# A change to a kernel

A Trainium2 kernel in raw Bass. Each change is traced through the code before it is run; then its result is given, and at the end why.

## The inputs

From the reference program:

~~~python
kernel_name = 'mk_conv_preact_d2_conv_nchw384_r4_25cd39'
_drawn_inputs = setup_inputs
def setup_inputs(seed: int=0):
    np.random.seed(seed)
    _w = jnp.asarray
    def _rec_inputs():
        import jax
        import jax.numpy as jnp
        _gk = jax.random.key(seed)
        x = -0.0002221 + 1 * jax.random.normal(jax.random.fold_in(_gk, 1), (16, 96, 16, 16), jnp.float32)
        return x
    x = _rec_inputs()
    def _L0_conv_setup():
        import jax, jax.numpy as jnp
        import numpy as np
        from jax import lax
        NUM_HEADS = 8
        EPS = 1e-12
        def _l2norm(t):
            n = jnp.sqrt(jnp.sum(t * t, axis=-1, keepdims=True))
            return t / jnp.maximum(n, EPS)
        key = jax.random.key(seed)
        k1, k2, k3, k4 = jax.random.split(key, 4)
        b, c, h, w = (16, 96, 16, 16)
        x = jax.random.normal(k1, (b, c, h, w), dtype=jnp.float32)
        w_qkv = jax.random.normal(k2, (3 * c, c), dtype=jnp.float32) * (1.0 / np.sqrt(c))
        w_dw = jax.random.normal(k3, (3 * c, 1, 3, 3), dtype=jnp.float32) * (1.0 / 3.0)
        w_proj = jax.random.normal(k4, (c, c), dtype=jnp.float32) * (1.0 / np.sqrt(c))
        temperature = jnp.ones((1, NUM_HEADS, 1, 1), dtype=jnp.float32)
        return {'x': x, 'w_qkv': w_qkv, 'w_dw': w_dw, 'w_proj': w_proj, 'temperature': temperature}
    _L0_conv_all = _L0_conv_setup()
    _L0_conv_in = {k: v for k, v in _L0_conv_all.items() if k in ('w_qkv', 'w_dw', 'w_proj', 'temperature')}
    del _L0_conv_all
    def _L1_conv_setup():
        import jax, jax.numpy as jnp
        import numpy as np
        B, C, H, W = (32, 96, 28, 28)
        E, HID, K = (4, 96, 2)
        key = jax.random.key(seed)
        ks = jax.random.split(key, 5)
        x = jax.random.normal(ks[0], (B, C, H, W), jnp.float32)
        gate_w = jax.random.normal(ks[1], (C, E), jnp.float32) * 0.02
        gate_b = jnp.zeros((E,), jnp.float32)
        w1 = jax.random.normal(ks[2], (E, HID, C), jnp.float32) * 0.02
        b1 = jnp.zeros((E, HID), jnp.float32)
        w2 = jax.random.normal(ks[3], (E, C, HID), jnp.float32) * 0.02
        b2 = jnp.zeros((E, C), jnp.float32)
        return {'x': x, 'gate_w': gate_w, 'gate_b': gate_b, 'w1': w1, 'b1': b1, 'w2': w2, 'b2': b2}
    _L1_conv_all = _L1_conv_setup()
    _L1_conv_in = {k: v for k, v in _L1_conv_all.items() if k in ('gate_w', 'gate_b', 'w1', 'b1', 'w2', 'b2')}
    del _L1_conv_all
    return {'x': x, 'L0_conv_w_qkv': _L0_conv_in['w_qkv'], 'L0_conv_w_dw': _L0_conv_in['w_dw'], 'L0_conv_w_proj': _L0_conv_in['w_proj'], 'L0_conv_temperature': _L0_conv_in['temperature'], 'L1_conv_gate_w': _L1_conv_in['gate_w'], 'L1_conv_gate_b': _L1_conv_in['gate_b'], 'L1_conv_w1': _L1_conv_in['w1'], 'L1_conv_b1': _L1_conv_in['b1'], 'L1_conv_w2': _L1_conv_in['w2'], 'L1_conv_b2': _L1_conv_in['b2']}
def setup_inputs(seed=0):
    import zlib
    import numpy as np
    out = dict(_drawn_inputs(seed))
    spreads = {'L0_conv_temperature': (1.0, 0.6),
     'L1_conv_gate_b': (0.0, 0.8),
     'L1_conv_b1': (0.0, 0.335),
     'L1_conv_b2': (0.0, 0.1)}
    factors = {'L1_conv_gate_w': 8.0}
    for name, (base, spread) in spreads.items():
        noise = np.random.default_rng([zlib.crc32(name.encode()), seed]).standard_normal(out[name].shape)
        drawn = base * np.exp(spread * noise) if base else spread * noise
        out[name] = jnp.asarray(drawn.astype(out[name].dtype))
    for name, factor in factors.items():
        out[name] = (out[name] * factor).astype(out[name].dtype)
    return out
~~~

## The kernel

This version passes the check below. Parts that the changes do not touch are left out, as marked.

~~~python
from contextlib import ExitStack
import concourse.bass as bass
from concourse import mybir
ALU = mybir.AluOpType
ACT = mybir.ActivationFunctionType
AX = mybir.AxisListType
F32 = mybir.dt.float32
F16 = mybir.dt.float16
BF16 = mybir.dt.bfloat16
B, C, H, W = 16, 96, 16, 16
HW = H * W
PAIRS = B // 2
T = 2 * HW
TILES = T // 128
TAPS = 9
HEADS = 8
D = C // HEADS
GROUP = C // 32
EXPERTS = 4
ED = EXPERTS * C
MT = ED // 128
QK = 2 * C
GN_EPS = 1e-5
L2_EPS = 1e-12
X_SCALE = 16.0
W_SCALE = 16.0
TINY = 1e-20
TOP_DIFF = 14
URANK = 6
U = 2 * URANK
VP = W + 1
VROWS = 2 * H + 1
PACKS = 6
CONSTS = [("ident", 128), ("avg", C), ("dev", C), ("head", C), ("slot", D), ("tri", 16),
          ("sel", 2), ("part", 3)]
CONST_AT = {}
# ... lines 37 to 40 left out
CONST_W = _at
def build(nc, x, w_qkv, w_dw, w_proj, temperature, gate_w, gate_b, w1, b1, w2, b2, consts, out):
    ctx = ExitStack()
    with ctx:
        def sb(name, shape, dt=F32):
            return ctx.enter_context(nc.sbuf_tensor(name, shape, dt))
        def sem(name):
            return ctx.enter_context(nc.semaphore(name))
        cst = sb("cst", [128, CONST_W])
        def const(name, parts):
            a, b = CONST_AT[name]
            return cst[0:parts, a:b]
# ... lines 53 to 86 left out
        w1_hi = sb("w1_hi", [C, MT, 128], F16)
        w1_lo = sb("w1_lo", [C, MT, 128], F16)
        w2T = sb("w2T", [128, MT, C])
        x_sb = sb("x_sb", [C, PAIRS, T])
        stats = sb("stats", [C, 4, 6])
        mv = sb("mv", [C, 4, 2])
        dev2 = sb("dev2", [C, 4])
# ... lines 94 to 97 left out
        xs = [sb(f"xs{p}", [C, T]) for p in range(2)]
        grid = [3, 2, H + 2, W]
        x_a = [sb(f"x_a{p}", [128, *grid], F16) for p in range(2)]
        x_b = [sb(f"x_b{p}", [128, *grid], F16) for p in range(2)]
        x_c = [sb(f"x_c{p}", [C, *grid[1:]], F16) for p in range(2)]
        x_lo = [sb(f"x_lo{p}", [C, *grid], F16) for p in range(2)]
# ... lines 104 to 123 left out
        mix_sb = sb("mix_sb", [C, 2, C])
# ... lines 125 to 129 left out
        NT = PAIRS * TILES
# ... lines 131 to 168 left out
        bank = [ctx.enter_context(nc.psum_tensor(f"bank{n}", [128, 512], F32)) for n in range(8)]
# ... lines 170 to 172 left out
        small_ps = bank[4]
# ... lines 174 to 176 left out
        MEAN, DEVI, VAR, MIX, LOGIT = 0, 4, 8, 16, 16 + QK
        SQ, RK = QK, QK + 4
# ... lines 179 to 181 left out
        in_x = [sem(f"in_x{i}") for i in range(2)]
        in_rest = sem("in_rest")
        ones_set = sem("ones_set")
        pads_set = sem("pads_set")
# ... lines 186 to 194 left out
        temp_ready = sem("temp_ready")
        late_T = sem("late_T")
        late_set = sem("late_set")
        stats_done = sem("stats_done")
        mv_ready = sem("mv_ready")
        mean_ready = sem("mean_ready")
        dev_ready = sem("dev_ready")
# ... lines 202 to 207 left out
        hi_mid = sem("hi_mid")
        hi_ready = sem("hi_ready")
        lo_mid = sem("lo_mid")
        lo_right = sem("lo_right")
        lo_left = sem("lo_left")
        packed = [sem(f"packed{p}") for p in range(2)]
        w_packed = sem("w_packed")
        w1_step = sem("w1_step")
# ... lines 216 to 219 left out
        tile_done = sem("tile_done")
# ... lines 221 to 232 left out
        mix_done = sem("mix_done")
        mix_ready = sem("mix_ready")
        out_done = sem("out_done")
        x1_done = sem("x1_done")
# ... lines 237 to 263 left out
        def wait(eng, s, value):
            if not isinstance(value, int) or value > 0:
                eng.wait_ge(s, value)
        def wait_apart(eng, s, value):
            wait(eng, s, value)
            if not isinstance(value, int):
                eng.sem_inc(passed, 1)
        def pair_packed(pair, parity):
            return 8 * PACKS * (pair - parity) + 16 * PACKS
        def inner(t, dx):
            return t[0:C, dx, :, 1:H + 1, :]
        def window(t, half, dy):
            r = 8 * half + dy
            return t[:, r:r + 8, :].rearrange("c h w -> c (h w)")
        def turns(eng, turn):
            def short(i):
                turn(i, i % 2, i + 1 < PAIRS, 0 <= i < PAIRS, 0 <= i - 1 < PAIRS, 0 <= i - 2 < PAIRS,
                     0 <= i - 3 < PAIRS - 1)
            for i in range(-1, 3):
                short(i)
            with eng.Fori(1, 3) as k:
                turn(2 * k + 1, 1, True, True, True, True, True)
                turn(2 * k + 2, 0, True, True, True, True, True)
            for i in range(7, PAIRS + 2):
                short(i)
        def v_window(dy, dx):
            at = (1 + dy) * VP + 1 + dx
            return v_grid[:, at:at + VROWS * VP].rearrange("c (r w) -> c r w", w=VP)[:, :, 0:W]
        block = ctx.enter_context(nc.Block())
        @block.sync
        def _(eng):
            def load(i, landed):
                eng.dma_start(x_sb[:, i, :].rearrange("c (b t) -> c b t", b=2), x_dram[i]).then_inc(landed, 16)
            def pack(i, par):
                wait_apart(eng, hi_ready, i + 1)
                wait_apart(eng, tile_done, 4 * (i - 1))
                eng.dma_start(x_b[par][0:C], x_a[par][0:C]).then_inc(packed[par], 16)
                wait_apart(eng, lo_left, i + 1)
                wait_apart(eng, lo_right, i + 1)
                eng.dma_start(x_a[par][C:128], x_lo[par][0:32]).then_inc(packed[par], 16)
                eng.dma_start(x_b[par][C:128], x_lo[par][32:64]).then_inc(packed[par], 16)
                for dx in range(3):
                    eng.dma_start(x_c[par][32 * dx:32 * dx + 32], x_lo[par][64:C, dx]).then_inc(packed[par], 16)
            load(0, in_x[0])
            eng.dma_start(wdw_all[:, :], w_dw[0:QK].rearrange("o a b c -> (o a b c)").unsqueeze(0)
                          .broadcast_to([C, QK * TAPS])).then_inc(in_dw, 16)
            load(1, in_x[1])
            pack(0, 0)
            eng.wait_ge(wc_hi_set, 3)
            eng.dma_start(w_a[C:128, :, :], w_a[0:32, :, :]).then_inc(w_packed, 16)
            eng.dma_start(w_b[C:128, :, :], w_a[32:64, :, :]).then_inc(w_packed, 16)
            for dx in range(3):
                eng.dma_start(w_c[32 * dx:32 * dx + 32, :, :],
                              w_a[64:C, :, :].rearrange("c (y x) o -> c y x o", y=3)[:, :, dx, :]).then_inc(w_packed, 16)
            for dst, src in ((wproj_sb[:, :], w_proj), (gate_w_sb[:, :], gate_w),
                             (w1_sb[:, :, :], w1.rearrange("e d c -> (e d) c")
                              .rearrange("(m p) c -> p m c", p=128)),
                             (w2_sb[:, :].rearrange("p (e d) -> p e d", e=EXPERTS), w2.rearrange("e o d -> o e d")),
                             (b2_sb[:, :], b2),
                             (gate_b_sb[:, :], gate_b.unsqueeze(0).broadcast_to([128, EXPERTS])),
                             (temp_all[:, :], temperature.rearrange("a h b c -> a (h b c)").broadcast_to([C, HEADS]))):
                eng.dma_start(dst, src).then_inc(in_late, 16)
            eng.dma_start(b1_sb[:, :], b1.rearrange("e d -> (e d)").rearrange("(m p) -> p m", p=128),
                          allow_slow_non_contiguous=True).then_inc(in_late, 16)
            for i in range(2, PAIRS):
                load(i, in_rest)
            pack(1, 1)
            with eng.Fori(1, PAIRS // 2) as k:
                for p in range(2):
                    pack(2 * k + p, p)
            with eng.Fori(0, PAIRS // 2) as k:
                for p in range(2):
                    i = 2 * k + p
                    eng.wait_ge(y_taken, i + 1)
                    eng.dma_start(out_dram[i], out_sb[p][:, :].rearrange("c (b t) -> c b t", b=2))\
                       .then_inc(stored[p], 16)
            for p in range(2):
                eng.wait_ge(stored[p], 16 * PAIRS // 2)
        @block.scalar
        def _(eng):
# ... lines 344 to 347 left out
            def copy_late():
                eng.wait_ge(late_T, 1)
                eng.copy(wprojT[:, :], out_ps[0:C, 0:C])
                eng.copy(w1_hi[:, :, :], hid_ps[1][0:C, 0:ED].rearrange("p (m d) -> p m d", m=MT))
                eng.copy(w2T[:, :, :], hid_ps[2][:, 0:MT * C].rearrange("p (m d) -> p m d", m=MT))\
                   .then_inc(late_set, 1)
            def take_v(i):
                eng.wait_ge(v_ready, i + 1)
                wait(eng, tap_done, 8 * i)
                if isinstance(i, int) and i == 0:
                    eng.wait_ge(pads_set, 1)
                grid = v_grid[:, VP:VP + 2 * (H + 1) * VP].rearrange(
                    "c (b h w) -> c b h w", b=2, w=VP)[:, :, 0:H, 1:W + 1]
                eng.copy(grid, v_ps[0:C, :].rearrange("c (b h w) -> c b h w", b=2, w=W)).then_inc(v_taken, 1)
            def centre_tap(i, par):
                eng.wait_ge(v_taken, i + 1)
                wait(eng, out_done, i - 1)
                if isinstance(i, int) and i == 0:
                    eng.wait_ge(prep, 6)
                eng.activation(v_acc[par][:, :, :], v_window(0, 0), ACT.Copy, scale=v_taps[:, 4:5])\
                   .then_inc(v_init, 1)
            def take_qk(i, b):
                eng.wait_ge(tile_done, TILES * i + 2 * b + 2)
                wait(eng, gram_done, i)
                src = qk_ps[b][:, 0:2 * QK].rearrange("p (t o) -> p t o", t=2)
                eng.copy(qk_sb[:, 2 * b:2 * b + 2, :], src)
                eng.activation(qk_sq[:, 2 * b:2 * b + 2, :], src, ACT.Square).then_inc(qk_taken, 1)
            def relu(m, par):
                for n in range(MT):
                    eng.wait_ge(hid_done, MT * m + n + 1)
                    eng.activation(hidden[:, m, n, :], hid_ps[n][:, :], ACT.Relu,
                                   bias=b1_sb[:, n:n + 1], scale=w1_back[:, n:n + 1]).then_inc(hid_free, 1)
            def turn(i, par, nxt, conv, att, moe, hid):
                q = 1 - par
                if conv:
                    take_v(i)
                eng.wait_ge(mean_ready, i + 2)
                eng.activation(dev2[:, :], small_ps[0:C, DEVI:DEVI + 4], ACT.Square).then_inc(dev_ready, 1)
                if conv:
                    centre_tap(i, par)
                if nxt:
                    eng.wait_ge(norm_done, i + 2)
                    wait(eng, lo_mid, i)
                    for b in range(2):
                        a = eng.activation(xs[q][:, b * HW:(b + 1) * HW], x_sb[:, i + 1, b * HW:(b + 1) * HW],
                                           ACT.Identity, scale=rstd[:, b:b + 1], bias=shift[:, b:b + 1])
                    a.then_inc(xs_ready, 1)
                    eng.wait_ge(xs_ready, i + 2)
                    wait(eng, tile_done, 4 * i)
                    if isinstance(i, int) and i <= 0:
                        eng.wait_ge(pads_set, i + 2)
                    src = xs[q][:, :].rearrange("c (b h w) -> c b h w", b=2, w=W)
                    eng.copy(inner(x_a[q], 1), src).then_inc(hi_mid, 1)
                    eng.copy(inner(x_a[q], 0)[:, :, :, 1:W], src[:, :, :, 0:W - 1])
                    eng.copy(inner(x_a[q], 2)[:, :, :, 0:W - 1], src[:, :, :, 1:W]).then_inc(hi_ready, 1)
                    eng.wait_ge(lo_mid, i + 2)
                    eng.copy(inner(x_lo[q], 2)[:, :, :, 0:W - 1], inner(x_lo[q], 1)[:, :, :, 1:W]).then_inc(lo_left, 1)
                if att:
                    eng.wait_ge(sc_ready, i)
                    eng.activation(sc_exp[:, :, :], sc_in[:, :, :], ACT.Exp).then_inc(exp_ready, 1)
                if conv:
                    take_qk(i, 0)
                if moe:
                    eng.wait_ge(norm_done, i + 2)
                    wait(eng, hid_free, MT * (i - 4) + MT + 3)
                    for b in range(2):
                        a = eng.activation(xn2[par][:, b * HW:(b + 1) * HW], x_sb[:, i - 2, b * HW:(b + 1) * HW],
                                           ACT.Identity, scale=rstd[:, 2 + b:3 + b], bias=shift[:, 2 + b:3 + b])
                    a.then_inc(xn2_ready, 1)
                    eng.wait_ge(xn2_ready, i - 1)
                    eng.copy(xn2_hi[par][:, :], xn2[par][:, :]).then_inc(xn2_hi_ready, 1)
                if att:
                    eng.wait_ge(mix_done, i)
                    wait(eng, out_done, i - 1)
                    eng.copy(mix_sb[:, :, :], small_ps[0:C, MIX:MIX + QK].rearrange("p (b o) -> p b o", b=2))\
                       .then_inc(mix_ready, 1)
                if isinstance(i, int) and i == -1:
                    for g in range(3):
                        eng.wait_ge(wc_full, g + 1)
                        eng.copy(w_a[0:C, 3 * g:3 * g + 3, :], wc[:, 3 * g:3 * g + 3, :]).then_inc(wc_hi_set, 1)
                        if g == 0:
                            eng.copy(wv_hi[:, :], v_ps[0:C, 0:C]).then_inc(wv_set, 1)
                if conv:
                    take_qk(i, 1)
                if isinstance(i, int) and i == 0:
                    copy_late()
                if hid:
                    relu(i - 3, q)
            turns(eng, turn)
            eng.wait_ge(g_step, 2)
            eng.activation(g_exp[:, :, :], g_in[:, :, :], ACT.Exp).then_inc(g_exp_ready, 1)
            relu(PAIRS - 1, 1)
            eng.wait_ge(g_step, TOP_DIFF)
            eng.activation(top_exp[:, :], top_diff[:, :], ACT.Exp).then_inc(top_exp_ready, 1)
            for n in range(4):
# ... lines 443 to 446 left out
        def _(eng):
            eng.memset(mv[:, :, :], 1.0)
            eng.memset(minus_half[:, :], -0.5).then_inc(ones_set, 1)
            for p in range(2):
                for t in (x_a[p], x_lo[p]):
                    for row in (0, H + 1):
                        eng.memset(t[0:C, :, :, row, :], 0.0)
                    eng.memset(inner(t, 0)[:, :, :, 0:1], 0.0)
                    z = eng.memset(inner(t, 2)[:, :, :, W - 1:W], 0.0)
                if p == 0:
                    z = eng.memset(v_grid[:, :], 0.0)
                z.then_inc(pads_set, 1)
            eng.memset(ones[:, :], 1.0).then_inc(ones_set, 1)
            def turn(i, par, nxt, conv, att, moe, hid):
                q = 1 - par
                if att:
                    sq = qk_sq[:, :, :].rearrange("p (b h) o -> p b h o", b=2)
                    wait_apart(eng, qk_taken, 2 * i)
                    eng.tensor_tensor(sq_sum[:, :, :], sq[:, :, 0, :], sq[:, :, 1, :], ALU.add).then_inc(sq_ready, 1)
                eng.wait_ge(eps_ready, i + 2)
                eng.tensor_tensor(rstd[:, :], var_eps[:, :], minus_half[:, :], ALU.pow).then_inc(rstd_ready, 1)
                if att:
                    eng.wait_ge(norm2_ready, i)
                    eng.tensor_tensor(rnorm[:, :], norm2[:, :], minus_half[:, :], ALU.pow).then_inc(rnorm_ready, 1)
                if nxt:
                    wait_apart(eng, lo_mid, i + 2)
                    eng.tensor_copy(inner(x_lo[q], 0)[:, :, :, 1:W], inner(x_lo[q], 1)[:, :, :, 0:W - 1])\
                       .then_inc(lo_right, 1)
                if moe:
                    wait_apart(eng, xn2_hi_ready, i - 1)
                    eng.tensor_tensor(xn2_lo[par][:, :], xn2[par][:, :], xn2_hi[par][:, :], ALU.subtract)\
                       .then_inc(xn2_lo_ready, 1)
            turns(eng, turn)
        @block.tensor
        def _(eng):
            def prepare_qkv():
                eng.wait_ge(prep, 5)
                for s in range(3):
                    to = sc_ps[0:C, s * C:(s + 1) * C] if s < 2 else v_ps[0:C, 0:C]
                    mm = eng.transpose(to, wqkv_scaled[:, s, :], const("ident", C)[:, 0:C])
                mm.then_inc(wT_ready, 1)
            def prepare_late():
                eng.wait_ge(w1_step, 4)
                eng.transpose(out_ps[0:C, 0:C], wproj_sb[:, :], const("ident", C)[:, 0:C])
                for m in range(MT):
                    eng.transpose(hid_ps[1][0:C, m * 128:(m + 1) * 128], w1_scaled[:, m, :], const("ident", 128))
                    mm = eng.transpose(hid_ps[2][:, m * C:(m + 1) * C], w2_sb[:, m * 128:(m + 1) * 128],
                                       const("ident", C)[:, 0:C])
                mm.then_inc(late_T, 1)
            def conv_taps(i, par, n, first, last):
                b, half = n // 2, n % 2
                if half == 0 and first == 0:
                    wait(eng, qk_taken, 2 * i + b - 1)
                ps = qk_ps[b][:, half * QK:(half + 1) * QK]
                for t in range(first, last):
# ... lines 502 to 516 left out
            def norm_means(i):
                eng.wait_ge(mv_ready, i + 2)
                wait(eng, norm_done, i + 1)
                wait(eng, logit_free, i - 1)
                if isinstance(i, int) and i == -1:
                    eng.wait_ge(in_c, 16)
                eng.matmul(small_ps[0:C, MEAN:MEAN + 4], const("avg", C), mv[:, :, 0], start=True, stop=True)
                eng.matmul(small_ps[0:C, DEVI:DEVI + 4], const("dev", C), mv[:, :, 0], start=True, stop=True)\
                   .then_inc(mean_ready, 1)
            def norm_vars(i):
                eng.wait_ge(vd_ready, i + 2)
                eng.matmul(small_ps[0:C, VAR:VAR + 4], const("avg", C), var_dev[:, :], start=True, stop=True)\
                   .then_inc(var_ready, 1)
            def project_v(i, par):
                eng.wait_ge(hi_ready, i + 1)
                eng.wait_ge(lo_mid, i + 1)
                wait(eng, v_taken, i)
                wait(eng, hid_free, MT * (i - 4) + 4)
                if isinstance(i, int) and i == 0:
                    eng.wait_ge(wv_set, 2)
                for n, (wt, xt) in enumerate(((wv_hi, x_a), (wv_lo, x_a), (wv_hi, x_lo))):
                    mm = eng.matmul(v_ps[0:C, :], wt[:, :], inner(xt[par], 1), start=(n == 0), stop=(n == 2))
                mm.then_inc(v_ready, 1)
            def gram(i):
                eng.wait_ge(qk_taken, 2 * i)
                wait(eng, rk_taken, i - 1)
                for b in range(2):
                    for h in range(2):
                        eng.matmul(sc_ps[0:C, b * C:(b + 1) * C], qk_sb[:, 2 * b + h, 0:C],
                                   qk_sb[:, 2 * b + h, C:QK], start=(h == 0), stop=(h == 1))
            def norms(i):
                eng.wait_ge(sq_ready, i)
                if isinstance(i, int) and i == 1:
                    eng.wait_ge(ones_set, 2)
                for b in range(2):
                    for kind in range(2):
                        at = SQ + 2 * kind + b
                        mm = eng.matmul(sc_ps[0:C, at:at + 1], sq_sum[:, b, kind * C:(kind + 1) * C],
                                        ones[:, 0:1], start=True, stop=True)
                mm.then_inc(gram_done, 1)
            def spread_rk(i):
                eng.wait_ge(diag_ready, i)
                eng.matmul(sc_ps[0:C, RK:RK + 2 * D], const("head", C), k_diag[:, :, :].rearrange("p b e -> p (b e)"),
                           start=True, stop=True).then_inc(rk_done, 1)
            def mix_heads(i):
                eng.wait_ge(attn_ready, i)
                eng.wait_ge(norm_done, i + 2)
                if isinstance(i, int) and i == 1:
                    eng.wait_ge(late_set, 1)
                for b in range(2):
                    mm = eng.matmul(small_ps[0:C, MIX + b * C:MIX + (b + 1) * C], attn[:, b, :], wprojT[:, :],
                                    start=True, stop=True)
                mm.then_inc(mix_done, 1)
            def apply_mix(i, par):
                eng.wait_ge(mix_ready, i)
                eng.wait_ge(tap_done, 8 * i)
                wait(eng, x1_done, i - 1)
                for b in range(2):
                    mm = eng.matmul(out_ps[0:C, b * HW:(b + 1) * HW], mix_sb[:, b, :],
                                    v_acc[1 - par][:, b * (H + 1):b * (H + 1) + H, :].rearrange("c h w -> c (h w)"),
                                    start=True, stop=True)
                mm.then_inc(out_done, 1)
            def gate(i, par, att):
                eng.wait_ge(xn2_ready, i - 1)
                if att:
                    eng.wait_ge(mix_ready, i)
                else:
                    eng.wait_ge(norm_done, i + 2)
                for t in range(TILES):
                    mm = eng.matmul(small_ps[:, LOGIT + 4 * t:LOGIT + 4 * t + 4], xn2[par][:, t * 128:(t + 1) * 128],
                                    gate_w_sb[:, :], start=True, stop=True)
                mm.then_inc(gate_done, 1)
            def first(m, par, lo, hi, v_count):
                for n in range(lo, hi):
                    eng.wait_ge(hid_free, MT * m + n + 1)
                    if n == 0:
                        if isinstance(m, int) and m == 0:
                            eng.wait_ge(w1_step, 5)
                        wait(eng, v_taken, v_count)
                        eng.wait_ge(xn2_lo_ready, m + 1)
                    ps = hid_ps[n][:, :]
                    eng.matmul(ps, w1_hi[:, n, :], xn2_hi[par][:, :], start=True, stop=False)
                    eng.matmul(ps, w1_lo[:, n, :], xn2_hi[par][:, :], start=False, stop=False)
                    eng.matmul(ps, w1_hi[:, n, :], xn2_lo[par][:, :], start=False, stop=True).then_inc(hid_done, 1)
            def turn(i, par, nxt, conv, att, moe, hid):
                if conv:
                    project_v(i, par)
                if att:
                    gram(i)
                norm_means(i)
                if conv:
                    conv_taps(i, par, 0, 0, 3)
                if att:
                    norms(i)
                norm_vars(i)
                if conv:
                    conv_taps(i, par, 0, 3, TAPS)
                    conv_taps(i, par, 1, 0, TAPS)
                    conv_taps(i, par, 2, 0, 3)
                if att:
                    spread_rk(i)
                if conv:
                    conv_taps(i, par, 2, 3, TAPS)
                    conv_taps(i, par, 3, 0, TAPS)
                if isinstance(i, int) and i == -1:
                    prepare_qkv()
                if isinstance(i, int) and i == 0:
                    prepare_late()
                if att:
                    mix_heads(i)
                if hid:
                    first(i - 3, 1 - par, 0, 2, i + 1 if conv else PAIRS)
                if att:
                    apply_mix(i, par)
                if moe:
                    gate(i, par, att)
                if hid:
                    first(i - 3, 1 - par, 2, MT, 0)
            turns(eng, turn)
            first(PAIRS - 1, 1, 0, MT, PAIRS)
            eng.wait_ge(present_ready, 1)
# ... lines 638 to 644 left out
            eng.wait_ge(on_cols_ready, 1)
            eng.wait_ge(x1_done, PAIRS)
            eng.matmul(out_ps[0:U, 0:C], on_cols[:, :], b2_sb[:, :], start=True, stop=True).then_inc(bias_done, 1)
            eng.wait_ge(u_ready, 1)
            eng.wait_ge(rk_taken, PAIRS)
# ... lines 650 to 656 left out
            def coefs(i):
                for m in range(MT):
                    wait_apart(eng, mixed_done, MT * i + m - MT + 1)
                    eng.matmul(bank[m][:, :], spread[:, m * 128:(m + 1) * 128], u_sb[:, bass.ts(i, T)],
                               start=True, stop=True).then_inc(coef_done, 1)
            def second(i, par):
                wait_apart(eng, y_taken, i - 1)
                ps = y_ps[par][0:C, :]
                eng.matmul(ps, bias_u[:, :], u_sb[:, bass.ts(i, T)], start=True, stop=False)
                for m in range(MT):
                    eng.wait_ge(mixed_done, MT * i + m + 1)
                    mm = eng.matmul(ps, w2T[:, m, :], h_mixed[par][:, m, :], start=False, stop=(m == MT - 1))
                mm.then_inc(y_done, 1)
# ... lines 670 to 687 left out
        def _(eng):
            eng.sem_inc(logit_free, 1)
            def prep_scales():
                eng.wait_ge(in_w, 32)
                eng.tensor_reduce(max_w[:, :], wqkv_sb[:, :, :], AX.X, ALU.max, apply_absolute_value=True)
                eng.tensor_reduce(max_dw[:, :], wdw_sb[:, :, :], AX.X, ALU.max, apply_absolute_value=True)\
                   .then_inc(prep, 1)
                eng.wait_ge(prep, 1)
                eng.tensor_tensor(row_max[:, 0:2], max_w[:, 0:2], max_dw[:, 0:2], ALU.mult)
                eng.tensor_copy(row_max[:, 2:3], max_w[:, 2:3]).then_inc(prep, 1)
                eng.wait_ge(prep, 2)
                eng.tensor_scalar(row_max[:, :], row_max[:, :], TINY, 1.0 / W_SCALE, ALU.max, ALU.mult)\
                   .then_inc(prep, 1)
                eng.wait_ge(prep, 3)
                eng.reciprocal(row_scale[:, :], row_max[:, :]).then_inc(prep, 1)
                eng.wait_ge(prep, 4)
                eng.tensor_tensor(wqkv_scaled[:, :, :], wqkv_sb[:, :, :],
                                  row_scale[:, :].unsqueeze(2).broadcast_to([C, 3, C]), ALU.mult).then_inc(prep, 1)
                eng.tensor_scalar(v_taps[:, :], wdw_sb[:, 2, :], row_max[:, 2:3], 1.0 / X_SCALE,
                                  ALU.mult, ALU.mult).then_inc(prep, 1)
# ... lines 708 to 723 left out
            def prep_w1():
                eng.wait_ge(in_late, 16 * 8)
                eng.tensor_reduce(max_w1[:, :], w1_sb[:, :, :], AX.X, ALU.max, apply_absolute_value=True)\
                   .then_inc(w1_step, 1)
                eng.wait_ge(w1_step, 1)
                eng.tensor_scalar(w1_row_max[:, :], max_w1[:, :], TINY, 1.0 / W_SCALE, ALU.max, ALU.mult)\
                   .then_inc(w1_step, 1)
                eng.wait_ge(w1_step, 2)
                eng.tensor_scalar(w1_back[:, :], w1_row_max[:, :], 1.0 / X_SCALE, None, ALU.mult)
                eng.reciprocal(w1_scale[:, :], w1_row_max[:, :]).then_inc(w1_step, 1)
                eng.wait_ge(w1_step, 3)
                eng.tensor_tensor(w1_scaled[:, :, :], w1_sb[:, :, :],
                                  w1_scale[:, :].unsqueeze(2).broadcast_to([128, MT, C]), ALU.mult)\
                   .then_inc(w1_step, 1)
# ... lines 738 to 747 left out
                eng.tensor_reduce(temp_sb[:, :], temp_own[:, :], AX.X, ALU.add).then_inc(temp_ready, 1)
                eng.wait_ge(temp_ready, 2)
                eng.wait_ge(floors_set, 2)
            def channel_stats(i, nxt, moe):
                if nxt:
                    for b in range(2):
                        s = eng.bn_stats(stats[:, b, :], x_sb[:, i + 1, b * HW:(b + 1) * HW])
                if moe:
                    wait_apart(eng, x1_done, i - 1)
                    for b in range(2):
                        s = eng.bn_stats(stats[:, 2 + b, :], x_sb[:, i - 2, b * HW:(b + 1) * HW])
                if nxt or moe:
                    s.then_inc(stats_done, 1)
                else:
                    eng.sem_inc(stats_done, 1)
                wait_apart(eng, stats_done, i + 2)
                if isinstance(i, int) and i == -1:
                    eng.wait_ge(ones_set, 1)
                for b in ((0, 1) if nxt else ()) + ((2, 3) if moe else ()):
                    s = eng.bn_aggr(mv[:, b, :], stats[:, b, :])
                if nxt or moe:
                    s.then_inc(mv_ready, 1)
                else:
                    eng.sem_inc(mv_ready, 1)
            def low_parts(i, q):
                eng.wait_ge(hi_mid, i + 2)
                wait(eng, tile_done, 4 * i)
                if isinstance(i, int) and i <= 0:
                    eng.wait_ge(pads_set, i + 2)
                src = inner(x_lo[q], 1)
                eng.tensor_tensor(src, xs[q][:, :].rearrange("c (b h w) -> c b h w", b=2, w=W),
                                  inner(x_a[q], 1), ALU.subtract).then_inc(lo_mid, 1)
            def turn(i, par, nxt, conv, att, moe, hid):
                q = 1 - par
                a, m = i - 1, i - 2
                if isinstance(i, int) and i <= 0:
                    eng.wait_ge(in_x[i + 1], 16)
                if isinstance(i, int) and i == 1:
                    eng.wait_ge(in_rest, 16 * (PAIRS - 2))
                channel_stats(i, nxt, moe)
                eng.wait_ge(mv_ready, i + 2)
                eng.wait_ge(dev_ready, i + 2)
                eng.tensor_tensor(var_dev[:, :], mv[:, :, 1], dev2[:, :], ALU.add).then_inc(vd_ready, 1)
                if isinstance(i, int) and i == -1:
                    prep_scales()
                if isinstance(i, int) and i == 1:
                    prep_late()
                    eng.wait_ge(late_set, 1)
                    eng.tensor_tensor(w1_lo[:, :, :], hid_ps[1][0:C, 0:ED].rearrange("p (m d) -> p m d", m=MT),
                                      w1_hi[:, :, :], ALU.subtract).then_inc(w1_step, 1)
                if att:
                    eng.wait_ge(gram_done, i)
# ... lines 800 to 821 left out
                       .then_inc(diag_ready, 1)
                    eng.tensor_scalar(q_fac[:, :], rnorm[:, 0:2], temp_sb[:, 0:1], None, ALU.mult)\
                       .then_inc(sm_step, 1)
                if nxt:
                    low_parts(i, q)
                if att:
                    eng.wait_ge(rk_done, i)
                    eng.wait_ge(sm_step, SM * a + 3)
# ... lines 830 to 837 left out
                    eng.wait_ge(sm_step, SM * a + 5)
                    eng.tensor_tensor(sc_in[:, :, :], sc_qk[:, :, :], sc_max[:, :].unsqueeze(2).broadcast_to([C, 2, D]),
                                      ALU.subtract).then_inc(sc_ready, 1)
                if conv:
                    taps(i, par, 2, 3)
                if att:
                    eng.wait_ge(exp_ready, i)
                    eng.tensor_reduce(sc_sum[:, :], sc_exp[:, :, :], AX.X, ALU.add).then_inc(sm_step, 1)
# ... lines 846 to 850 left out
                    eng.wait_ge(sm_step, SM * a + 8)
                    wait(eng, mix_done, i - 1)
                    for b in range(2):
                        s = eng.tensor_tensor(attn[:, b, :].rearrange("p (h e) -> p h e", h=HEADS),
# ... lines 855 to 861 left out
                if isinstance(i, int) and i == 0:
                    prep_w1()
                if conv:
                    taps(i, par, 5, 8)
                if att:
                    eng.wait_ge(out_done, i)
                    eng.tensor_tensor(x_sb[:, a, :], x_sb[:, a, :], out_ps[0:C, :], ALU.add).then_inc(x1_done, 1)
                if moe:
                    eng.wait_ge(gate_done, i - 1)
                    eng.scalar_tensor_tensor(
                        out=logits[:, m, :, :],
                        in0=small_ps[:, LOGIT:LOGIT + 4 * TILES].rearrange("p (t e) -> p t e", t=TILES),
                        scalar=1.0 / X_SCALE, in1=gate_b_sb[:, :].unsqueeze(1).broadcast_to([128, TILES, EXPERTS]),
                        op0=ALU.mult, op1=ALU.add).then_inc(logit_free, 1)
            SM = 8
            OUTER = [(dy, dx) for dy in (-1, 0, 1) for dx in (-1, 0, 1) if (dy, dx) != (0, 0)]
            def taps(i, par, lo, hi):
                if lo == 0:
                    eng.wait_ge(v_init, i + 1)
                for n in range(lo, hi):
                    dy, dx = OUTER[n]
                    t = 3 * (dy + 1) + dx + 1
                    wait(eng, tap_done, 8 * i + n)
                    eng.scalar_tensor_tensor(out=v_acc[par][:, :, :], in0=v_window(dy, dx), scalar=v_taps[:, t:t + 1],
                                             in1=v_acc[par][:, :, :], op0=ALU.mult, op1=ALU.add).then_inc(tap_done, 1)
            turns(eng, turn)
            steps = [0]
            def step(ins):
                steps[0] += 1
                ins.then_inc(g_step, 1)
                eng.wait_ge(g_step, steps[0])
# ... lines 893 to 960 left out
            def mix(i, par):
                wait(eng, y_done, i - 1)
                for m in range(MT):
                    eng.wait_ge(coef_done, MT * i + m + 1)
                    eng.tensor_tensor(h_mixed[par][:, m, :], hidden[:, i, m, :], bank[m][:, :], ALU.mult)\
                       .then_inc(mixed_done, 1)
            def add(i, par):
                eng.wait_ge(y_done, i + 1)
                wait(eng, stored[par], 8 * (i - par))
                eng.tensor_tensor(out_sb[par][:, :], x_sb[:, i, :], y_ps[par][0:C, :], ALU.add)\
                   .then_inc(y_taken, 1)
# ... lines 972 to 1001 left out
_INS = ["x", "L0_conv_w_qkv", "L0_conv_w_dw", "L0_conv_w_proj", "L0_conv_temperature", "L1_conv_gate_w",
        "L1_conv_gate_b", "L1_conv_w1", "L1_conv_b1", "L1_conv_w2", "L1_conv_b2"]
def kernel(**inputs):
# ... lines 1005 to 1010 left out
    for name, a in named:
        arrays[f"in_{name}"] = a
        args.append(nc.dram_tensor(f"in_{name}", a.shape, mybir.dt.from_np(a.dtype), kind="ExternalInput").ap())
    out = nc.dram_tensor("out_0", (B, C, H, W), F32, kind="ExternalOutput").ap()
# ... lines 1015 to 1018 left out
~~~

## The check

Each version is built for the chip and then run in the instruction-level simulator with its race detector on. The run must end, and the outputs must be finite and agree with the reference within bounds. A version can fail by a data race, a semaphore race, a deadlock, NaN or inf, wrong values, a read of memory that it has not written, or a refusal by the build. The simulator fills memory that was never written with NaN and refuses most reads of bytes that still belong to an earlier tile.

## Change 1, to the kernel above

~~~diff
--- before.py
+++ after.py
@@ -87,7 +87,7 @@
         w1_hi = sb("w1_hi", [C, MT, 128], F16)
         w1_lo = sb("w1_lo", [C, MT, 128], F16)
         w2T = sb("w2T", [128, MT, C])
-        x_sb = sb("x_sb", [C, PAIRS, T])
+        x_sb = sb("x_sb", [C, PAIRS + 1, T])
         stats = sb("stats", [C, 4, 6])
         mv = sb("mv", [C, 4, 2])
         dev2 = sb("dev2", [C, 4])
@@ -195,7 +195,8 @@
         temp_ready = sem("temp_ready")
         late_T = sem("late_T")
         late_set = sem("late_set")
-        stats_done = sem("stats_done")
+        x_stats_done = sem("x_stats_done")
+        x1_stats_done = sem("x1_stats_done")
         mv_ready = sem("mv_ready")
         mean_ready = sem("mean_ready")
         dev_ready = sem("dev_ready")
@@ -208,8 +209,7 @@
         hi_mid = sem("hi_mid")
         hi_ready = sem("hi_ready")
         lo_mid = sem("lo_mid")
-        lo_right = sem("lo_right")
-        lo_left = sem("lo_left")
+        lo_ready = sem("lo_ready")
         packed = [sem(f"packed{p}") for p in range(2)]
         w_packed = sem("w_packed")
         w1_step = sem("w1_step")
@@ -298,8 +298,7 @@
                 wait_apart(eng, hi_ready, i + 1)
                 wait_apart(eng, tile_done, 4 * (i - 1))
                 eng.dma_start(x_b[par][0:C], x_a[par][0:C]).then_inc(packed[par], 16)
-                wait_apart(eng, lo_left, i + 1)
-                wait_apart(eng, lo_right, i + 1)
+                wait_apart(eng, lo_ready, i + 1)
                 eng.dma_start(x_a[par][C:128], x_lo[par][0:32]).then_inc(packed[par], 16)
                 eng.dma_start(x_b[par][C:128], x_lo[par][32:64]).then_inc(packed[par], 16)
                 for dx in range(3):
@@ -372,18 +371,17 @@
                 src = qk_ps[b][:, 0:2 * QK].rearrange("p (t o) -> p t o", t=2)
                 eng.copy(qk_sb[:, 2 * b:2 * b + 2, :], src)
                 eng.activation(qk_sq[:, 2 * b:2 * b + 2, :], src, ACT.Square).then_inc(qk_taken, 1)
-            def relu(m, par):
-                for n in range(MT):
+            def relu(m, lo, hi):
+                for n in range(lo, hi):
                     eng.wait_ge(hid_done, MT * m + n + 1)
                     eng.activation(hidden[:, m, n, :], hid_ps[n][:, :], ACT.Relu,
                                    bias=b1_sb[:, n:n + 1], scale=w1_back[:, n:n + 1]).then_inc(hid_free, 1)
             def turn(i, par, nxt, conv, att, moe, hid):
                 q = 1 - par
-                if conv:
-                    take_v(i)
                 eng.wait_ge(mean_ready, i + 2)
                 eng.activation(dev2[:, :], small_ps[0:C, DEVI:DEVI + 4], ACT.Square).then_inc(dev_ready, 1)
                 if conv:
+                    take_v(i)
                     centre_tap(i, par)
                 if nxt:
                     eng.wait_ge(norm_done, i + 2)
@@ -400,11 +398,14 @@
                     eng.copy(inner(x_a[q], 1), src).then_inc(hi_mid, 1)
                     eng.copy(inner(x_a[q], 0)[:, :, :, 1:W], src[:, :, :, 0:W - 1])
                     eng.copy(inner(x_a[q], 2)[:, :, :, 0:W - 1], src[:, :, :, 1:W]).then_inc(hi_ready, 1)
-                    eng.wait_ge(lo_mid, i + 2)
-                    eng.copy(inner(x_lo[q], 2)[:, :, :, 0:W - 1], inner(x_lo[q], 1)[:, :, :, 1:W]).then_inc(lo_left, 1)
                 if att:
                     eng.wait_ge(sc_ready, i)
                     eng.activation(sc_exp[:, :, :], sc_in[:, :, :], ACT.Exp).then_inc(exp_ready, 1)
+                if nxt:
+                    eng.wait_ge(lo_mid, i + 2)
+                    src = inner(x_lo[q], 1)
+                    eng.copy(inner(x_lo[q], 0)[:, :, :, 1:W], src[:, :, :, 0:W - 1])
+                    eng.copy(inner(x_lo[q], 2)[:, :, :, 0:W - 1], src[:, :, :, 1:W]).then_inc(lo_ready, 1)
                 if conv:
                     take_qk(i, 0)
                 if moe:
@@ -416,11 +417,6 @@
                     a.then_inc(xn2_ready, 1)
                     eng.wait_ge(xn2_ready, i - 1)
                     eng.copy(xn2_hi[par][:, :], xn2[par][:, :]).then_inc(xn2_hi_ready, 1)
-                if att:
-                    eng.wait_ge(mix_done, i)
-                    wait(eng, out_done, i - 1)
-                    eng.copy(mix_sb[:, :, :], small_ps[0:C, MIX:MIX + QK].rearrange("p (b o) -> p b o", b=2))\
-                       .then_inc(mix_ready, 1)
                 if isinstance(i, int) and i == -1:
                     for g in range(3):
                         eng.wait_ge(wc_full, g + 1)
@@ -432,11 +428,18 @@
                 if isinstance(i, int) and i == 0:
                     copy_late()
                 if hid:
-                    relu(i - 3, q)
+                    relu(i - 3, 0, 1)
+                if att:
+                    eng.wait_ge(mix_done, i)
+                    wait(eng, out_done, i - 1)
+                    eng.copy(mix_sb[:, :, :], small_ps[0:C, MIX:MIX + QK].rearrange("p (b o) -> p b o", b=2))\
+                       .then_inc(mix_ready, 1)
+                if hid:
+                    relu(i - 3, 1, MT)
             turns(eng, turn)
             eng.wait_ge(g_step, 2)
             eng.activation(g_exp[:, :, :], g_in[:, :, :], ACT.Exp).then_inc(g_exp_ready, 1)
-            relu(PAIRS - 1, 1)
+            relu(PAIRS - 1, 0, MT)
             eng.wait_ge(g_step, TOP_DIFF)
             eng.activation(top_exp[:, :], top_diff[:, :], ACT.Exp).then_inc(top_exp_ready, 1)
             for n in range(4):
@@ -447,6 +450,7 @@
         def _(eng):
             eng.memset(mv[:, :, :], 1.0)
             eng.memset(minus_half[:, :], -0.5).then_inc(ones_set, 1)
+            eng.memset(x_sb[:, PAIRS, :], 0.0).then_inc(ones_set, 1)
             for p in range(2):
                 for t in (x_a[p], x_lo[p]):
                     for row in (0, H + 1):
@@ -457,6 +461,11 @@
                     z = eng.memset(v_grid[:, :], 0.0)
                 z.then_inc(pads_set, 1)
             eng.memset(ones[:, :], 1.0).then_inc(ones_set, 1)
+            def low_parts(i, q):
+                wait_apart(eng, hi_mid, i + 2)
+                wait_apart(eng, tile_done, 4 * i)
+                eng.tensor_tensor(inner(x_lo[q], 1), xs[q][:, :].rearrange("c (b h w) -> c b h w", b=2, w=W),
+                                  inner(x_a[q], 1), ALU.subtract).then_inc(lo_mid, 1)
             def turn(i, par, nxt, conv, att, moe, hid):
                 q = 1 - par
                 if att:
@@ -469,9 +478,7 @@
                     eng.wait_ge(norm2_ready, i)
                     eng.tensor_tensor(rnorm[:, :], norm2[:, :], minus_half[:, :], ALU.pow).then_inc(rnorm_ready, 1)
                 if nxt:
-                    wait_apart(eng, lo_mid, i + 2)
-                    eng.tensor_copy(inner(x_lo[q], 0)[:, :, :, 1:W], inner(x_lo[q], 1)[:, :, :, 0:W - 1])\
-                       .then_inc(lo_right, 1)
+                    low_parts(i, q)
                 if moe:
                     wait_apart(eng, xn2_hi_ready, i - 1)
                     eng.tensor_tensor(xn2_lo[par][:, :], xn2[par][:, :], xn2_hi[par][:, :], ALU.subtract)\
@@ -547,7 +554,7 @@
             def norms(i):
                 eng.wait_ge(sq_ready, i)
                 if isinstance(i, int) and i == 1:
-                    eng.wait_ge(ones_set, 2)
+                    eng.wait_ge(ones_set, 3)
                 for b in range(2):
                     for kind in range(2):
                         at = SQ + 2 * kind + b
@@ -622,16 +629,16 @@
                     prepare_qkv()
                 if isinstance(i, int) and i == 0:
                     prepare_late()
+                if hid:
+                    first(i - 3, 1 - par, 0, 2, i + 1 if conv else PAIRS)
                 if att:
                     mix_heads(i)
                 if hid:
-                    first(i - 3, 1 - par, 0, 2, i + 1 if conv else PAIRS)
+                    first(i - 3, 1 - par, 2, MT, 0)
                 if att:
                     apply_mix(i, par)
                 if moe:
                     gate(i, par, att)
-                if hid:
-                    first(i - 3, 1 - par, 2, MT, 0)
             turns(eng, turn)
             first(PAIRS - 1, 1, 0, MT, PAIRS)
             eng.wait_ge(present_ready, 1)
@@ -748,46 +755,33 @@
                 eng.tensor_reduce(temp_sb[:, :], temp_own[:, :], AX.X, ALU.add).then_inc(temp_ready, 1)
                 eng.wait_ge(temp_ready, 2)
                 eng.wait_ge(floors_set, 2)
-            def channel_stats(i, nxt, moe):
+            def x_stats(j):
+                for b in range(2):
+                    s = eng.bn_stats(stats[:, b, :], x_sb[:, j, b * HW:(b + 1) * HW])
+                s.then_inc(x_stats_done, 1)
+            def x1_stats(j):
+                wait_apart(eng, x1_done, j + 1)
+                for b in range(2):
+                    s = eng.bn_stats(stats[:, 2 + b, :], x_sb[:, j, b * HW:(b + 1) * HW])
+                s.then_inc(x1_stats_done, 1)
+            def channel_means(i, nxt, moe):
                 if nxt:
-                    for b in range(2):
-                        s = eng.bn_stats(stats[:, b, :], x_sb[:, i + 1, b * HW:(b + 1) * HW])
+                    wait_apart(eng, x_stats_done, i + 2)
                 if moe:
-                    wait_apart(eng, x1_done, i - 1)
-                    for b in range(2):
-                        s = eng.bn_stats(stats[:, 2 + b, :], x_sb[:, i - 2, b * HW:(b + 1) * HW])
-                if nxt or moe:
-                    s.then_inc(stats_done, 1)
-                else:
-                    eng.sem_inc(stats_done, 1)
-                wait_apart(eng, stats_done, i + 2)
-                if isinstance(i, int) and i == -1:
-                    eng.wait_ge(ones_set, 1)
+                    wait_apart(eng, x1_stats_done, i - 1)
                 for b in ((0, 1) if nxt else ()) + ((2, 3) if moe else ()):
                     s = eng.bn_aggr(mv[:, b, :], stats[:, b, :])
-                if nxt or moe:
-                    s.then_inc(mv_ready, 1)
-                else:
-                    eng.sem_inc(mv_ready, 1)
-            def low_parts(i, q):
-                eng.wait_ge(hi_mid, i + 2)
-                wait(eng, tile_done, 4 * i)
-                if isinstance(i, int) and i <= 0:
-                    eng.wait_ge(pads_set, i + 2)
-                src = inner(x_lo[q], 1)
-                eng.tensor_tensor(src, xs[q][:, :].rearrange("c (b h w) -> c b h w", b=2, w=W),
-                                  inner(x_a[q], 1), ALU.subtract).then_inc(lo_mid, 1)
+                s.then_inc(mv_ready, 1)
             def turn(i, par, nxt, conv, att, moe, hid):
                 q = 1 - par
                 a, m = i - 1, i - 2
-                if isinstance(i, int) and i <= 0:
-                    eng.wait_ge(in_x[i + 1], 16)
-                if isinstance(i, int) and i == 1:
-                    eng.wait_ge(in_rest, 16 * (PAIRS - 2))
-                channel_stats(i, nxt, moe)
+                if att:
+                    taps(a, q, 6, 7)
                 eng.wait_ge(mv_ready, i + 2)
                 eng.wait_ge(dev_ready, i + 2)
                 eng.tensor_tensor(var_dev[:, :], mv[:, :, 1], dev2[:, :], ALU.add).then_inc(vd_ready, 1)
+                if att:
+                    taps(a, q, 7, 8)
                 if isinstance(i, int) and i == -1:
                     prep_scales()
                 if isinstance(i, int) and i == 1:
@@ -822,8 +816,8 @@
                        .then_inc(diag_ready, 1)
                     eng.tensor_scalar(q_fac[:, :], rnorm[:, 0:2], temp_sb[:, 0:1], None, ALU.mult)\
                        .then_inc(sm_step, 1)
-                if nxt:
-                    low_parts(i, q)
+                if conv:
+                    taps(i, par, 2, 3)
                 if att:
                     eng.wait_ge(rk_done, i)
                     eng.wait_ge(sm_step, SM * a + 3)
@@ -838,8 +832,13 @@
                     eng.wait_ge(sm_step, SM * a + 5)
                     eng.tensor_tensor(sc_in[:, :, :], sc_qk[:, :, :], sc_max[:, :].unsqueeze(2).broadcast_to([C, 2, D]),
                                       ALU.subtract).then_inc(sc_ready, 1)
-                if conv:
-                    taps(i, par, 2, 3)
+                if isinstance(i, int) and i == -1:
+                    eng.wait_ge(in_x[1], 16)
+                if isinstance(i, int) and i == 0:
+                    eng.wait_ge(in_rest, 16 * (PAIRS - 2))
+                ahead = not isinstance(i, int) or i + 2 < PAIRS
+                if ahead:
+                    x_stats(i + 2)
                 if att:
                     eng.wait_ge(exp_ready, i)
                     eng.tensor_reduce(sc_sum[:, :], sc_exp[:, :, :], AX.X, ALU.add).then_inc(sm_step, 1)
@@ -862,10 +861,11 @@
                 if isinstance(i, int) and i == 0:
                     prep_w1()
                 if conv:
-                    taps(i, par, 5, 8)
+                    taps(i, par, 5, 6)
                 if att:
                     eng.wait_ge(out_done, i)
                     eng.tensor_tensor(x_sb[:, a, :], x_sb[:, a, :], out_ps[0:C, :], ALU.add).then_inc(x1_done, 1)
+                    x1_stats(a)
                 if moe:
                     eng.wait_ge(gate_done, i - 1)
                     eng.scalar_tensor_tensor(
@@ -873,6 +873,8 @@
                         in0=small_ps[:, LOGIT:LOGIT + 4 * TILES].rearrange("p (t e) -> p t e", t=TILES),
                         scalar=1.0 / X_SCALE, in1=gate_b_sb[:, :].unsqueeze(1).broadcast_to([128, TILES, EXPERTS]),
                         op0=ALU.mult, op1=ALU.add).then_inc(logit_free, 1)
+                if ahead or att:
+                    channel_means(i + 1, ahead, att)
             SM = 8
             OUTER = [(dy, dx) for dy in (-1, 0, 1) for dx in (-1, 0, 1) if (dy, dx) != (0, 0)]
             def taps(i, par, lo, hi):
@@ -884,6 +886,10 @@
                     wait(eng, tap_done, 8 * i + n)
                     eng.scalar_tensor_tensor(out=v_acc[par][:, :, :], in0=v_window(dy, dx), scalar=v_taps[:, t:t + 1],
                                              in1=v_acc[par][:, :, :], op0=ALU.mult, op1=ALU.add).then_inc(tap_done, 1)
+            eng.wait_ge(in_x[0], 16)
+            x_stats(0)
+            eng.wait_ge(ones_set, 1)
+            channel_means(-1, True, False)
             turns(eng, turn)
             steps = [0]
             def step(ins):
~~~

### Trace

1. Hunks in order.
- `x_sb` gains slot 8.
- `stats_done` becomes `x_stats_done` and `x1_stats_done`. `lo_right` and `lo_left` become `lo_ready`.
- Sync: `pack` waits `lo_ready`.
- Scalar: `relu` takes a range, `take_v` follows `dev2`, both shifted x_lo copies move here after the Exp, and the mix copy sits between relu 0 and relu 1..2.
- GpSimd: memset of `x_sb[:, PAIRS]` with a third `ones_set`; `low_parts` replaces the right shift.
- Tensor: `ones_set` 3, and `first` is placed around `mix_heads`, before `apply_mix` and `gate`.
- Vector: statistics run one turn ahead, and taps 6 and 7 slide into the next turn.

2. Does `mv_ready` reach i+2 in every turn? The prologue gives 1, which serves turn -1. Turn i adds one when `ahead or att`. `ahead` holds for -1..5 and, being symbolic, for all loop turns 3..6; `att` holds for 1..8. Turns -1..8 therefore give 10 more, 11 in all, and turn 9 needs 11. `s` is always bound, since at least one of the two flags is true.

3. Are the flags right for turn i+1? `att` at i equals `moe` at i+1. At i=1, `x1_stats(0)` gives count 1, and `channel_means(2, True, True)` waits x_stats_done 4 and x1_stats_done 1. The x counts are 0, 1, 2, 3 from the prologue and turns -1, 0, 1, so 4. At i=6, `x_stats(8)` makes the count 9, and `channel_means(7)` waits 9. At i=7, `ahead` is False; a=6 makes x1_stats_done 7, and the wait is 8-1=7. At i=8 the wait is 8, with a=7. The counts agree.

4. What does `x_stats(8)` read? Slot 8 exists through `PAIRS + 1` and holds zeros. It must be ordered after the GpSimd memset, but vector's own wait is only `ones_set` 1. `norms(1)` waits `ones_set` 3, which is the sum of all three increments; `gram_done` follows it, and vector has `eng.wait_ge(gram_done, i)` from turn 1. Turn 6 is thus ordered. Zeros give mean 0 and variance 0, so rstd is finite under GN_EPS. Turn 7 has nxt False and uses no slot 0 or 1 result. No load writes slot 8.

5. Are input loads landed? `in_x[0]` precedes x_stats(0), `in_x[1]` is waited in turn -1 before x_stats(1), and `in_rest` 96 in turn 0 before x_stats(2). Could `in_rest` be circular? Sync issues those loads after pack(0,0) and `wc_hi_set` 3. pack(0,0) needs hi_ready 1 and lo_ready 1, and `wc_hi_set` also comes from scalar turn -1. pack(1,1) stands behind the loads. `prep_weights` is unseen, but its place in turn -1 relative to turn 0 is not changed by the printed diff.

6. Overwrites of mv and stats. `channel_means(i+1)` writes mv after vector waited `dev_ready` i+2, which follows `mean_ready` on the second matmul, so TensorE's reads are over. var_dev read mv on vector, and `norm_done` of that turn comes through later cross-engine waits. stats slots are rewritten after `mv_ready` i+2. On vector a same-engine read-after-write needs a wait or an explicit drain: aggr waits both stats counters, and x1_stats waits `x1_done` a+1, reached by the add just before it.

7. Taps 6 and 7. `taps(a, q, 6, 7)` waits tap_done 8a+6, and q is the parity of a. In turn 3 this is pair 2, parity 0. take_v(i) would overwrite v_grid; it waits tap_done 8i. Would that deadlock? Tap 7 stands behind `dev_ready` i+2. Scalar now increments `dev_ready` before take_v, so the circle that the old scalar order would have made is absent. `mean_ready` needs project_v(i), which waits v_taken i, from the previous turn. At turn 8, `att` finishes pair 7: 64, the value apply_mix(8) waits for.

8. v_acc: centre_tap(i) waits out_done i-1, covering apply_mix(i-1), which reads pair i-2 of the same parity.

9. low_parts on GpSimd. Operands are SBUF only: xs F32, x_a F16, output x_lo F16, on C partitions. PSUM is not touched. `hi_mid` i+2 covers xs and the centre of x_a. tile_done 4i covers older readers of x_lo[q], pair i-1. The lost `pads_set` wait concerns its own engine's memsets, whose bytes (rows 0 and H+1, edge columns of dx 0 and 2) are disjoint from `inner(..., 1)`. For DMA readers, scalar waits pads_set i+2 before `lo_ready`.

10. xs and x_lo reuse. Scalar writes xs[q] after lo_mid i, the increment of turn i-2. Its two shift copies follow lo_mid i+2, and the increment on the second covers both, ScalarE being strict FIFO. Their WAR against old pack DMAs is covered by tile_done 4i, waited earlier in the turn; the packed wait inside `conv_taps` is left out.

11. Can scalar hang at Exp before lo copies? sc_ready needs rk_done, which stands after `conv_taps(i, par, 2, 0, 3)`. Its printed wait is qk_taken 2i, from turn i-1. pack(i) needs lo_ready i+1, also from turn i-1. GpSimd reaches low_parts after rnorm; norm2 comes from gram_done, which needs only sq_ready and older qk. Nothing points back to the later scalar steps.

12. Tensor and scalar reorder, turn 5, m=2. first(2, n=0) waits hid_free 7, v_taken 6 and xn2_lo_ready 3, all from earlier steps. relu n=0 follows hid_done 7. mix_heads(5) then gives mix_done 5; scalar copies; first n=2 waits hid_free 9, the previous turn's relu given an initial 3 (unseen, unchanged). relu 1 and 2 run after the mix copy; apply_mix waits mix_ready 5. There is no cycle. After the turns, first(7) and relu(7, 0, 3) match.

13. xn2[par] reuse: scalar at turn i waits hid_free 3(i-4)+6, relu(i-4, 2), whose matmul is in turn i-1. gate(i-2), the older reader of xn2[par], is earlier in TensorE's order even though gate moved after first. xn2_hi and xn2_lo were read by first(i-4), also finished.

14. Bank 4 may collide by bank × 32-partition quadrant, as the Trainium skill's PSUM page says, whatever the columns. norm_means(i) now sees `mv_ready` early, so what else orders it? The logit read: logit_free i-1, which is 1 initially plus one per turn from 2, hence i-1 after turn i-1. The mix copy: apply_mix(i-1) waited mix_ready. The norm read: norm_done i+1. norm_vars follows vd_ready after dev_ready; mix_heads has norm_done i+2; gate has mix_ready i, or norm_done when att is False. All closed.

15. Space: x_sb grows 2 KiB per partition; the total cannot be formed. Semaphore count is unchanged. `conv_taps`, `prep_late` and parts of `turn` are left out.

16. Weighing: no fault was found in the printed lines. The riskiest new access is `x_stats(8)` in turn 6 reading the GpSimd memset, closed by `eng.wait_ge(ones_set, 3)` through gram_done. Next is early norm_means on bank 4, closed by `logit_free` and `mix_ready`. The forecast is a pass, with small doubt over unseen lines and space.

Verdict before the run: it passes the check (chance of passing: 86 in 100).

### Result

The version passed the check.

## Why change 1 passed

A near version deadlocked:

~~~text
DeadlockException: Deadlock detected!
simulate(): machine quiescent with 52 timeline(s) still parked — deadlock:
  core 0 I-101: parked on SemWait { wait: SyncWait { sync_type: semaphore, id: 132, ant_name: Some("hi_ready"), wait_mode: sem_ge_reg, wait_value: None, wait_reg: Some("SP_tmp_98") }, receive_overhead_ns: 0 }
  core 0 I-1963: parked on SemWait { wait: SyncWait { sync_type: semaphore, id: 124, ant_name: Some("dev_ready"), wait_mode: sem_ge_imm, wait_value: Some(3), wait_reg: None }, receive_overhead_ns: 7 }
[cut]
~~~

From that version to this one:

~~~diff
--- before.py
+++ after.py
@@ -379,9 +379,8 @@
             def turn(i, par, nxt, conv, att, moe, hid):
                 q = 1 - par
-                if conv:
-                    take_v(i)
                 eng.wait_ge(mean_ready, i + 2)
                 eng.activation(dev2[:, :], small_ps[0:C, DEVI:DEVI + 4], ACT.Square).then_inc(dev_ready, 1)
                 if conv:
+                    take_v(i)
                     centre_tap(i, par)
                 if nxt:
~~~

The easiest place to break is vector turn i. It issues `taps(a, q, 6, 7)`, then `eng.wait_ge(dev_ready, i + 2)`, and only later `taps(a, q, 7, 8)`. The eighth tap of pair i-1 therefore stands behind `dev_ready`, while `take_v(i)` needs all eight through `wait(eng, tap_done, 8 * i)`. The version holds because scalar squares into `dev2` and increments `dev_ready` before `take_v(i)`. `mean_ready` needs no `v_taken` later than i.

The near version differs only in calling `take_v(i)` first. In turn 1 scalar would wait `tap_done` 8, with vector having issued seven taps and waiting `dev_ready` 3. The message shows exactly that second wait, `dev_ready` with value 3, which is turn 1. The parked `hi_ready` wait with a register value, `SP_tmp_98`, is the looped `pack`, likely starved because scalar never reaches later `hi_ready` increments. Scalar's own parked wait is in the cut part, so naming it rests on the code.

In the kernel before the change `take_v` first was safe: `taps(i, par, 5, 8)` finished all eight taps within turn i, ahead of the next `dev_ready` wait.

The rule comes from the code: an in-order engine must not wait for work that its peer issues only after this engine's own later increment.

The trace in hindsight. The forecast was right. Step 7 decided it: it asks whether tap 7 behind `dev_ready` would deadlock `take_v`, and closes it with the new scalar order, the very lines in which the near version differs.

One false step. Step 11 says `gram_done` "needs only sq_ready and older qk". `norms(i)` also stands behind `project_v(i)`, the `rk_taken` i-1 wait, `norm_means(i)` and `conv_taps(i, par, 0, 0, 3)`; their printed waits still lead to no later scalar step.

Step 16 ranks `x_stats(8)` riskiest rather than the step 7 order.

Step 10 (packed wait), step 12 (initial 3 in `hid_free`), step 5 (`prep_weights`) and step 15 (space) rest on left-out lines. The pass settles these for the simulator and build; nothing for the chip.

To carry over. When part of an engine's work is moved behind a wait on a peer, check that the peer gives that increment before any wait of its own for the moved work, counting the semaphore for the first full turn.
